# Second kept chunk per early adjacency row, held in idle parts of `y_acc` and `x_rows`, with ring, kept-slot and column-order bookkeeping adapted

A Trainium2 kernel in raw Bass, reviewed for correctness before it was run.

## The reference

~~~python
import numpy as np
import jax
import jax.numpy as jnp
def _softmax(x, axis=-1):
    return jax.nn.softmax(x, axis=axis)
def _gelu(x):
    return jax.nn.gelu(x, approximate=True)
def _silu(x):
    return jax.nn.silu(x)
def _sigmoid(x):
    return jax.nn.sigmoid(x)
def _layernorm(x, axis=-1, eps=1e-05):
    m = jnp.mean(x, axis=axis, keepdims=True)
    v = jnp.var(x, axis=axis, keepdims=True)
    return (x - m) / jnp.sqrt(v + eps)
def _scatter_add(tgt, idx, src, axis=0):
    return tgt.at[idx].add(src)
def _segment_sum(src, seg, n):
    return jax.ops.segment_sum(src, seg, n)
kernel_name = 'mk_adj_resnorm_d1_adj_r2_2c1de7'
def setup_inputs(seed: int=0):
    np.random.seed(seed)
    _w = jnp.asarray
    def _rec_inputs():
        import jax
        import jax.numpy as jnp
        _gk = jax.random.key(seed)
        x = -0.000929 + 1 * jax.random.normal(jax.random.fold_in(_gk, 1), (8192, 128), jnp.float32)
        _a = jax.random.bernoulli(jax.random.fold_in(_gk, 2), 0.000244141, (8192, 8192))
        _a = jnp.logical_or(_a, jnp.eye(8192, dtype=bool))
        _af = _a.astype(jnp.float32)
        _af = _af * jax.random.uniform(jax.random.fold_in(_gk, 3), (8192, 8192), jnp.float32, 0.05, 1)
        adj = _af
        return (x, adj)
    x, adj = _rec_inputs()
    def _L0_gnn_setup():
        import jax, jax.numpy as jnp
        import numpy as np
        N = 4096
        F_IN = 128
        F_OUT = 128
        key = jax.random.key(seed)
        k1, k2, k3, k4 = jax.random.split(key, 4)
        x = jax.random.normal(k1, (N, F_IN), dtype=jnp.float32)
        adjacency = jax.random.uniform(k2, (N, N), dtype=jnp.float32)
        W = jax.random.normal(k3, (F_OUT, F_IN), dtype=jnp.float32) * (1.0 / np.sqrt(F_IN))
        b = jax.random.normal(k4, (F_OUT,), dtype=jnp.float32) * 0.01
        return {'x': x, 'adjacency': adjacency, 'W': W, 'b': b}
    _L0_gnn_all = _L0_gnn_setup()
    _L0_gnn_in = {k: v for k, v in _L0_gnn_all.items() if k in ('W', 'b')}
    del _L0_gnn_all
    return {'x': x, 'adj': adj, 'L0_gnn_W': _L0_gnn_in['W'], 'L0_gnn_b': _L0_gnn_in['b']}
def reference(x, adj, L0_gnn_W, L0_gnn_b):
    import jax
    import jax.numpy as jnp
    def _L0_gnn_ref(x, adjacency, W, b):
        import jax, jax.numpy as jnp
        import numpy as np
        N = 4096
        F_IN = 128
        F_OUT = 128
        a_hat = adjacency + jnp.eye(adjacency.shape[0], dtype=adjacency.dtype)
        dinv = jnp.sum(a_hat, axis=1) ** (-0.5)
        a_norm = dinv[:, None] * a_hat * dinv[None, :]
        support = x @ W.T + b
        return a_norm @ support
    x = _layernorm(x + _L0_gnn_ref(x, adj, L0_gnn_W, L0_gnn_b), axis=-1)
    return x
_drawn_inputs = setup_inputs
def setup_inputs(seed=0):
    import zlib
    import numpy as np
    out = dict(_drawn_inputs(seed))
    spreads = {}
    factors = {'L0_gnn_b': 6.437}
    for name, (base, spread) in spreads.items():
        noise = np.random.default_rng([zlib.crc32(name.encode()), seed]).standard_normal(out[name].shape)
        drawn = base * np.exp(spread * noise) if base else spread * noise
        out[name] = jnp.asarray(drawn.astype(out[name].dtype))
    for name, factor in factors.items():
        out[name] = (out[name] * factor).astype(out[name].dtype)
    return out
~~~

## The kernel before

This version passed the check below.

~~~python
from contextlib import ExitStack
import concourse.bass as bass
from concourse import mybir
F32 = mybir.dt.float32
F32R = mybir.dt.float32r
BF16 = mybir.dt.bfloat16
ALU = mybir.AluOpType
ACT = mybir.ActivationFunctionType
AX_X = mybir.AxisListType.X
P = 128
T = 4
CH = T * P
U = 4
RING = U
RRING = 4
KEEP = 1
FIN = 4
V_LD = 2
V_R = 1
AHEAD = 2
LAG = 2
R_FIRST = 2
EPS = 1e-5
def runs(first, end):
    trips = max(end - first, 0) // U
    looped = trips if trips > 1 else 0
    return ([(first, looped)] if looped else []) + [(k, 0) for k in range(first + looped * U, end)]
def each(eng, spans, body):
    for base, trips in spans:
        if trips:
            with eng.Fori(0, trips) as q:
                for i in range(base, base + U):
                    body(i, q)
        else:
            body(base, 0)
def resnorm_gnn(nc, x, adj, W, b, out):
    N, F = x.shape
    G = N // CH
    assert F == P and tuple(adj.shape) == (N, N) and N % CH == 0 and G > 2 * U
    LAST = G - 1
    def unit_row(g):
        return g * g
    def unit_d(g):
        return g * g + g
    def unit_c(g):
        return g * g + g + 1
    def l_before(g):
        return g * (g - 1) // 2
    def summed_before(g):
        return g * (g + 1) // 2
    def r_ringed(g):
        return max(G - 1 - g - KEEP, 0)
    def r_kept(g):
        return min(G - 1 - g, KEEP)
    def r_ringed_before(g):
        return sum(r_ringed(h) for h in range(g))
    def r_shared_before(g):
        return sum(r_ringed(h) + r_kept(h) for h in range(1, g))
    def c_kept(g):
        return min(g, KEEP)
    def ring_row(g):
        return g * g - sum(c_kept(h) for h in range(g))
    def ring_c(g):
        return ring_row(g) + g + 1
    def ring_unit(r):
        g = max(h for h in range(G) if ring_row(h) <= r)
        k = r - ring_row(g)
        return g, k, unit_row(g) + k + (c_kept(g) if k > g else 0)
    def c_row(g, i, q):
        return g - 1 - i if i < c_kept(g) and isinstance(q, int) else q * U + (i - KEEP)
    x_g = x.rearrange("(g t p) f -> g p t f", p=P, t=T)
    out_g = out.rearrange("(g t p) f -> g p t f", p=P, t=T)
    def group(ap, g):
        return ap[g] if isinstance(g, int) else ap[bass.ds(g, 1)].rearrange("a p t f -> (a p) t f")
    def chunk(g, c):
        return adj[bass.ds(g * CH, CH), bass.ds(c * CH, CH)].rearrange("(t p) c -> p t c", p=P)
    with ExitStack() as ctx:
        def sb(name, shape, dtype=F32):
            return ctx.enter_context(nc.sbuf_tensor(name, shape, dtype))
        def sem(name):
            return ctx.enter_context(nc.semaphore(name))
        def bank(name, n):
            return ctx.enter_context(nc.psum_tensor(name, [P, n, CH], F32))
        ring = sb("ring", [P, RING, T, CH])
        r_ring = sb("r_ring", [P, RRING, T, CH])
        support = sb("support", [P, G, T, F])
        y_acc = sb("y_acc", [P, LAST, CH])
        a_hi = sb("a_hi", [P, T, CH], F32R)
        a_lo = sb("a_lo", [P, T, CH], F32R)
        l_hi = sb("l_hi", [P, 2, T, F], F32R)
        l_lo = sb("l_lo", [P, 2, T, F], F32R)
        d_hi = sb("d_hi", [P, T, F], F32R)
        d_lo = sb("d_lo", [P, T, F], F32R)
        unused_r = sb("unused_r", [P, T - V_R, CH], BF16)
        unused_ld = sb("unused_ld", [P, T - V_LD, CH], BF16)
        part = sb("part", [P, 2, T, G])
        row_sum = sb("row_sum", [P, 2, T])
        deg = sb("deg", [P, G, T])
        dinv = sb("dinv", [P, G, T])
        neg_half = sb("neg_half", [P, T])
        ident = sb("ident", [P, P])
        w_rows = sb("w_rows", [P, F])
        w_t = sb("w_t", [P, F])
        bias = sb("bias", [P, F])
        x_rows = sb("x_rows", [P, FIN, T, F])
        result = sb("result", [P, 2, T, F])
        flip = sb("flip", [P, 2, CH])
        kept = [sb(f"kept{d}", [P, d + 1, T, CH]) for d in range(1, KEEP + 1)]
        own_share = sb("own_share", [P, T, F])
        stats = sb("stats", [P, 2, T, 6])
        halves = sb("halves", [P, FIN, 3, T])
        diff_sq = sb("diff_sq", [P, T])
        m2_part = sb("m2_part", [P, T])
        var4 = sb("var4", [P, T])
        half_rstd = sb("half_rstd", [P, T])
        rstd = sb("rstd", [P, FIN, T])
        shift = sb("shift", [P, FIN, T])
        ps_t = bank("ps_t", T)
        ps_row = bank("ps_row", 1)
        ps_col = bank("ps_col", 2)
        ps_fin = bank("ps_fin", 1)
        const_in = sem("const_in")
        x_in = [sem(f"x_in{k}") for k in range(FIN)]
        ring_in = [sem(f"ring_in{k}") for k in range(RING)]
        r_in = [sem(f"r_in{k}") for k in range(RRING)]
        kept_in = [[sem(f"kept{d}_in{k}") for k in range(d + 1)] for d in range(1, KEEP + 1)]
        stored = [sem(f"stored{k}") for k in range(2)]
        zeroed = sem("zeroed")
        const_set = sem("const_set")
        wt_done = sem("wt_done")
        wt_copied = sem("wt_copied")
        xt_done = sem("xt_done")
        xt_copied = sem("xt_copied")
        sup_done = sem("sup_done")
        sup_copied = sem("sup_copied")
        trans_done = sem("trans_done")
        hi_done = sem("hi_done")
        lo_done = sem("lo_done")
        mm_done = sem("mm_done")
        ld_sum_v = sem("ld_sum_v")
        ld_sum_a = sem("ld_sum_a")
        r0_sum = sem("r0_sum")
        r_sum_v = sem("r_sum_v")
        r_sum_a = sem("r_sum_a")
        row_summed = sem("row_summed")
        deg_ready = sem("deg_ready")
        dinv_ready = sem("dinv_ready")
        ds_ready = sem("ds_ready")
        d_hi_ready = sem("d_hi_ready")
        d_lo_ready = sem("d_lo_ready")
        l_hi_ready = sem("l_hi_ready")
        l_lo_ready = sem("l_lo_ready")
        row_saved = sem("row_saved")
        col_added = sem("col_added")
        y_turned = sem("y_turned")
        pool_step = sem("pool_step")
        own_scaled = sem("own_scaled")
        base_ready = sem("base_ready")
        z_ready = sem("z_ready")
        stats_step = sem("stats_step")
        stats_ready = sem("stats_ready")
        scale_ready = sem("scale_ready")
        normed = sem("normed")
        block = ctx.enter_context(nc.Block())
        def early(g):
            return g <= LAST and r_ringed(g) + r_kept(g) + AHEAD > g - 1
        def r_with_c(g):
            return min(g - 1, r_ringed(g) + r_kept(g)) if g > 1 else R_FIRST
        def r_after_l(g):
            return min(r_with_c(g) + g, r_ringed(g) + r_kept(g))
        def total_first(g):
            return not early(g) or r_with_c(g) + g - 1 >= r_ringed(g) + r_kept(g)
        def rest_of_r(eng, g, ringed, with_kept):
            first = r_after_l(g)
            peeled = min(max(first, RRING), max(r_ringed(g), first))
            each(eng, [(k, 0) for k in range(first, min(peeled, r_ringed(g)))] + runs(peeled, r_ringed(g)), ringed)
            for m in range(max(first, r_ringed(g)), r_ringed(g) + r_kept(g)):
                with_kept(m - r_ringed(g) + 1)
        def ld_with_c(g, k):
            return [n for n in range(AHEAD) if max(g - AHEAD + n, 0) == k]
        def fin_row(i, q):
            return LAST if (isinstance(q, int) and i == 0) else c_row(LAST, i - 1, q)
        def ring_at(s0, i):
            return (s0 + i) % RING
        def ring_landed(eng, s0, i, q):
            eng.wait_ge(ring_in[ring_at(s0, i)], (q + ((s0 + i) // RING + 1)) * 16)
        def r_landed(eng, n0, i, q):
            eng.wait_ge(r_in[(n0 + i) % RRING], (q * (U // RRING) + ((n0 + i) // RRING + 1)) * 16)
        def kept_at(g, d):
            n = g % (d + 1)
            return kept[d - 1][:, n], kept_in[d - 1][n], (g // (d + 1) + 1) * 16
        @block.sync
        def _(sp):
            def load_ring(g, c, r0, i, q):
                if r0 + i >= RING:
                    h, k, last = ring_unit(r0 + i - RING)
                    if k <= h:
                        sp.wait_ge(ld_sum_v, q * U + (summed_before(h) + k + 1))
                        sp.wait_ge(ld_sum_a, q * U + (summed_before(h) + k + 1))
                    elif not isinstance(q, int):
                        sp.wait_ge(ld_sum_v, summed_before(h + 1))
                    sp.wait_ge(trans_done, (q * U + (last + 1)) * T)
                slot = ring_at(r0, i)
                sp.dma_start(ring[:, slot], chunk(g, c)).then_inc(ring_in[slot], 16)
            def load_ld(g):
                return lambda i, q: load_ring(g, q * U + i, ring_row(g), i, q)
            def load_c(g):
                def body(i, q):
                    if i >= c_kept(g):
                        load_ring(c_row(g, i, q), g, ring_c(g) - c_kept(g), i, q)
                return body
            def load_r(g):
                def body(i, q):
                    n0 = r_ringed_before(g)
                    if n0 + i >= RRING:
                        n = n0 + i - RRING
                        h = max(h for h in range(G) if r_ringed(h) and r_ringed_before(h) <= n)
                        count = (r_shared_before(h) if h else 0) + n - r_ringed_before(h) + 1
                        if h == 0:
                            sp.wait_ge(r0_sum, q * U + count)
                        else:
                            sp.wait_ge(r_sum_v, q * U + count)
                            sp.wait_ge(r_sum_a, q * U + count)
                    slot = (n0 + i) % RRING
                    sp.dma_start(r_ring[:, slot], chunk(g, q * U + (i + g + 1 + KEEP))).then_inc(r_in[slot], 16)
                return body
            def load_kept(g, d):
                to, landed, _ = kept_at(g, d)
                if g >= d + 1:
                    sp.wait_ge(trans_done, (unit_c(g - 1) + d) * T)
                sp.dma_start(to, chunk(g, g + d)).then_inc(landed, 16)
            sp.dma_start(w_rows[:], W).then_inc(const_in, 16)
            sp.dma_start(bias[:], b.rearrange("(a f) -> a f", a=1).to_broadcast([P, F])).then_inc(const_in, 16)
            load_ld(0)(0, 0)
            each(sp, [(k, 0) for k in range(RRING)] + runs(RRING, r_ringed(0)), load_r(0))
            for d in range(1, KEEP + 1):
                load_kept(0, d)
            def load_r_or_kept(g, m):
                if m < r_ringed(g):
                    load_r(g)(m, 0)
                elif m < r_ringed(g) + r_kept(g):
                    load_kept(g, m - r_ringed(g) + 1)
            for m in range(R_FIRST):
                load_r(1)(m, 0)
            for g in range(G):
                if g > 0 and early(g):
                    for k in range(g):
                        if k + AHEAD <= g:
                            load_ld(g)(k + AHEAD, 0)
                        load_r_or_kept(g, r_with_c(g) + k)
                    rest_of_r(sp, g, load_r(g), lambda d: load_kept(g, d))
                elif g > 0:
                    each(sp, [(k, 0) for k in range(1, min(g, RING))] + runs(RING, g), load_ld(g))
                    load_ld(g)(g, 0)
                if early(g + 1):
                    for k in range(g):
                        load_c(g)(k, 0)
                        if k < r_with_c(g + 1):
                            load_r_or_kept(g + 1, k)
                    for k in range(AHEAD):
                        load_ld(g + 1)(k, 0)
                elif g < LAST:
                    both = r_ringed(g + 1)
                    peeled = min(both, KEEP + RING)
                    each(sp, [(k, 0) for k in range(peeled)] + runs(peeled, both),
                         lambda i, q: (load_c(g)(i, q), load_r(g + 1)(i, q)))
                    hidden = g - AHEAD - KEEP
                    peeled = max(both, min(hidden, KEEP + RING))
                    each(sp, [(k, 0) for k in range(both, peeled)] + runs(peeled, hidden), load_c(g))
                    for d in range(1, r_kept(g + 1) + 1):
                        load_kept(g + 1, d)
                    for k in range(hidden, g):
                        load_c(g)(k, 0)
                    load_ld(g + 1)(0, 0)
                else:
                    each(sp, [(k, 0) for k in range(KEEP + RING)] + runs(KEEP + RING, g), load_c(g))
        @block.gpsimd
        def _(pool):
            nc.gpsimd.memset(ident[:], 0.0).then_inc(zeroed, 1)
            nc.gpsimd.memset(neg_half[:], -0.5).then_inc(const_set, 1)
            pool.wait_ge(zeroed, 1)
            nc.gpsimd.affine_select(out=ident[:], in_=ident[:], compare_op=ALU.not_equal, fill=1.0, base=0,
                                    pattern=[[-1, P]], channel_multiplier=1).then_inc(const_set, 1)
            pool.wait_ge(const_set, 2)
            for g in range(G):
                def stage_lo(i, q):
                    slot = (l_before(g) + i) % 2
                    pool.wait_ge(l_hi_ready, q * U + (l_before(g) + i + 1))
                    nc.gpsimd.tensor_tensor(l_lo[:, slot],
                                            support[:, bass.ds(q * U + i, 1)].rearrange("p a t f -> p (a t) f"),
                                            l_hi[:, slot].bitcast(F32), ALU.subtract).then_inc(l_lo_ready, 1)
                each(pool, runs(0, g), stage_lo)
                pool.wait_ge(deg_ready, g + 1)
                nc.gpsimd.tensor_tensor(dinv[:, g], deg[:, g], neg_half[:], ALU.pow).then_inc(dinv_ready, 1)
                pool.wait_ge(dinv_ready, g + 1)
                if g == 0:
                    pool.wait_ge(sup_copied, G)
                nc.gpsimd.tensor_tensor(support[:, g], support[:, g],
                                        dinv[:, g].unsqueeze(2).to_broadcast([P, T, F]), ALU.mult)\
                  .then_inc(ds_ready, 1)
            def prepare(e):
                slot = e % FIN
                rows = fin_row(e, 0)
                if e >= 1:
                    pool.wait_ge(base_ready, e)
                nc.gpsimd.tensor_tensor(own_share[:], support[:, rows],
                                        dinv[:, rows].unsqueeze(2).to_broadcast([P, T, F]),
                                        ALU.mult).then_inc(own_scaled, 1)
                pool.wait_ge(own_scaled, e + 1)
                pool.wait_ge(x_in[slot], ((G + e) // FIN + 1) * 16)
                nc.gpsimd.tensor_tensor(x_rows[:, slot], own_share[:], x_rows[:, slot], ALU.add)\
                  .then_inc(base_ready, 1)
            def scale(e):
                slot = e % FIN
                pool.wait_ge(stats_ready, e + 1)
                if e >= FIN:
                    pool.wait_ge(normed, e - FIN + 1)
                if e >= 1:
                    pool.wait_ge(scale_ready, 2 * e)
                nc.gpsimd.tensor_scalar(m2_part[:], halves[:, slot, 2], 4.0 / F, 4.0 * EPS, ALU.mult, ALU.add)\
                  .then_inc(pool_step, 1)
                nc.gpsimd.tensor_tensor(diff_sq[:], halves[:, slot, 1], halves[:, slot, 1], ALU.mult)\
                  .then_inc(pool_step, 1)
                pool.wait_ge(pool_step, 4 * e + 2)
                nc.gpsimd.tensor_tensor(var4[:], m2_part[:], diff_sq[:], ALU.add).then_inc(pool_step, 1)
                pool.wait_ge(pool_step, 4 * e + 3)
                nc.gpsimd.tensor_tensor(half_rstd[:], var4[:], neg_half[:], ALU.pow).then_inc(pool_step, 1)
                pool.wait_ge(pool_step, 4 * e + 4)
                nc.gpsimd.tensor_tensor(shift[:, slot], halves[:, slot, 0], half_rstd[:], ALU.mult)\
                  .then_inc(scale_ready, 1)
                nc.gpsimd.tensor_scalar(rstd[:, slot], half_rstd[:], 2.0, None, ALU.mult).then_inc(scale_ready, 1)
            pool.wait_ge(ds_ready, G)
            for e in range(2):
                prepare(e)
            for e in range(G):
                if e + 2 < G:
                    prepare(e + 2)
                scale(e)
        @block.scalar
        def _(act):
            def load_x(k, slot):
                act.dma_start(x_rows[:, slot], group(x_g, k)).then_inc(x_in[slot], 16)
            for k in range(FIN):
                load_x(k, k)
            act.wait_ge(wt_done, 1)
            nc.scalar.copy(w_t[:], ps_fin[:, 0, 0:F]).then_inc(wt_copied, 1)
            def copy_x(i, q, more):
                act.wait_ge(xt_done, q * U + i + 1)
                if i >= 2:
                    act.wait_ge(sup_done, q * U + (i - 1))
                nc.scalar.copy(flip[:, i % 2], ps_t[:, i % 2]).then_inc(xt_copied, 1)
                if more:
                    load_x(q * U + (i + FIN), i % FIN)
            def part_at(g, c, t):
                return part[:, g % 2, t, bass.ds(c, 1)]
            def sum_share(chunk_in, g, c, first, unused, summed, before, landed):
                def step(t):
                    if t == first:
                        if not isinstance(before, int) or before > 0:
                            act.wait_ge(summed, before)
                        landed()
                    done = nc.scalar.activation(unused[:, t - first], chunk_in[:, t], ACT.Copy,
                                                accum_out=part_at(g, c, t))
                    if t == T - 1:
                        done.then_inc(summed, 1)
                return [lambda t=t: step(t) for t in range(first, T)]
            def sum_ld(g, i, q):
                return sum_share(ring[:, ring_at(ring_row(g), i)], g, q * U + i, V_LD, unused_ld, ld_sum_a,
                                 q * U + (summed_before(g) + i), lambda: ring_landed(act, ring_row(g), i, q))
            def sum_r(g, i, q):
                n0 = r_ringed_before(g)
                return sum_share(r_ring[:, (n0 + i) % RRING], g, q * U + (i + g + 1 + KEEP), V_R, unused_r, r_sum_a,
                                 q * U + (r_shared_before(g) + i), lambda: r_landed(act, n0, i, q))
            def sum_kept(g, d):
                at, landed, value = kept_at(g, d)
                return sum_share(at, g, g + d, V_R, unused_r, r_sum_a, r_shared_before(g) + r_ringed(g) + d - 1,
                                 lambda: act.wait_ge(landed, value))
            each(act, [(0, 0), (1, 0)], lambda i, q: copy_x(i, q, True))
            for step in sum_ld(0, 0, 0):
                step()
            each(act, runs(2, G - FIN), lambda i, q: copy_x(i, q, True))
            for k in range(G - FIN, G):
                copy_x(k, 0, False)
            def stage_hi(g, i, q):
                if i + l_before(g) >= 2:
                    last = (unit_row(g) + i - 1) if i >= 2 else unit_d(g - 1)
                    act.wait_ge(mm_done, (q * U + last) * T)
                if i == 0:
                    act.wait_ge(ds_ready, g)
                nc.scalar.copy(l_hi[:, (l_before(g) + i) % 2],
                               support[:, bass.ds(q * U + i, 1)].rearrange("p a t f -> p (a t) f"))\
                  .then_inc(l_hi_ready, 1)
            def evac(s0, i, q, j):
                act.wait_ge(trans_done, (q * U + (s0 + i)) * T + (j + 1))
                if s0 + i >= 1:
                    act.wait_ge(mm_done, (q * U + (s0 + i - 1)) * T + (j + 1))
                nc.scalar.copy(a_hi[:, j], ps_t[:, j]).then_inc(hi_done, 1)
            def unit(s0, i, q, more=True, steps=()):
                steps = list(steps)
                for n, j in enumerate((2, 3, 0, 1)):
                    if n < 2 or more:
                        evac(s0, i + n // 2, q, j)
                    if n < len(steps) and steps[n]:
                        steps[n]()
                for step in steps[T:]:
                    step()
            def unit_l(g):
                def body(i, q):
                    unit(unit_row(g), i, q, True, [lambda: stage_hi(g, i + 1, q), *sum_ld(g, i + AHEAD, q)])
                return body
            def split_ds(g):
                act.wait_ge(ds_ready, g + 1)
                if g > 0:
                    act.wait_ge(mm_done, unit_row(g) * T)
                nc.scalar.copy(d_hi[:], support[:, g]).then_inc(d_hi_ready, 1)
            def sum_r_or_kept(g, m):
                if m < r_ringed(g):
                    return sum_r(g, m, 0)
                return sum_kept(g, m - r_ringed(g) + 1) if m < r_ringed(g) + r_kept(g) else []
            def run(steps):
                for step in steps:
                    step()
            evac(0, 0, 0, 0)
            evac(0, 0, 0, 1)
            for m in range(R_FIRST):
                run(sum_r(1, m, 0))
            for g in range(G):
                if g > 0 and early(g):
                    for k in range(g):
                        steps = [lambda: stage_hi(g, k + 1, 0)] if k + 1 < g else []
                        if k + AHEAD <= g:
                            steps += sum_ld(g, k + AHEAD, 0)
                        steps += sum_r_or_kept(g, r_with_c(g) + k)
                        if k == g - 1 and total_first(g):
                            steps = [None, None, lambda: split_ds(g)]
                        unit(unit_row(g), k, 0, True, steps)
                    rest_of_r(act, g, lambda i, q: run(sum_r(g, i, q)), lambda d: run(sum_kept(g, d)))
                elif g > 0:
                    each(act, runs(0, g - 1), unit_l(g))
                    unit(unit_row(g), g - 1, 0, True, [None, None, lambda: split_ds(g)])
                if not total_first(g):
                    split_ds(g)
                unit(unit_d(g), 0, 0)
                act.wait_ge(mm_done, (unit_d(g) + 1) * T)
                nc.scalar.copy(y_acc[:, g] if g < LAST else flip[:, 0], ps_row[:, 0]).then_inc(row_saved, 1)
                if g < LAST:
                    stage_hi(g + 1, 0, 0)
                if early(g + 1):
                    for k in range(g):
                        steps = sum_r_or_kept(g + 1, k) if k < r_with_c(g + 1) else []
                        for n in ld_with_c(g, k):
                            steps += sum_ld(g + 1, n, 0)
                        unit(unit_c(g), k, 0, True, steps)
                    if g == 0:
                        run(sum_ld(1, 0, 0) + sum_ld(1, 1, 0))
                elif g < LAST:
                    both = r_ringed(g + 1)
                    each(act, [(k, 0) for k in range(min(both, KEEP))] + runs(KEEP, both),
                         lambda i, q: unit(unit_c(g), i, q, True, sum_r(g + 1, i, q)))
                    hidden = g - AHEAD - KEEP
                    each(act, [(k, 0) for k in range(both, min(hidden, KEEP))] + runs(max(both, KEEP), hidden),
                         lambda i, q: unit(unit_c(g), i, q))
                    for n in range(KEEP):
                        steps = sum_kept(g + 1, n + 1) if n < r_kept(g + 1) else []
                        unit(unit_c(g), hidden + n, 0, True, steps)
                    for n in range(AHEAD):
                        unit(unit_c(g), hidden + KEEP + n, 0, True, sum_ld(g + 1, n, 0))
            def load_res(i, q):
                slot = i % FIN
                act.dma_start(x_rows[:, slot], group(x_g, fin_row(i, q))).then_inc(x_in[slot], 16)
            def norm(i, q, more):
                def step(t):
                    if t == 0:
                        act.wait_ge(scale_ready, q * (2 * U) + 2 * i + 2)
                        if i >= 2:
                            act.wait_ge(stored[i % 2], (q * (U // 2) + i // 2) * 16)
                    done = nc.scalar.activation(result[:, i % 2, t], x_rows[:, i % FIN, t], ACT.Identity,
                                                bias=shift[:, i % FIN, t:t + 1], scale=rstd[:, i % FIN, t:t + 1])
                    if t == T - 1:
                        done.then_inc(normed, 1)
                        act.wait_ge(normed, q * U + i + 1)
                        act.dma_start(group(out_g, fin_row(i, q)), result[:, i % 2]).then_inc(stored[i % 2], 16)
                        if more:
                            load_res(i + FIN, q)
                return [lambda t=t: step(t) for t in range(T)]
            for e in range(FIN):
                load_res(e, 0)
            s0 = unit_c(LAST)
            peeled = LAG + 1 + KEEP
            each(act, [(k, 0) for k in range(peeled)] + runs(peeled, LAST - 1),
                 lambda i, q: unit(s0, i, q, True, norm(i - LAG, q, True) if i >= LAG else ()))
            unit(s0, LAST - 1, 0, False, norm(LAST - 1 - LAG, 0, False))
            for e in range(LAST - LAG, G):
                run(norm(e, 0, False))
            for k in range(2):
                act.wait_ge(stored[k], G // 2 * 16)
        @block.vector
        def _(dve):
            def sum_ld(g, i, q):
                ring_landed(dve, ring_row(g), i, q)
                nc.vector.tensor_reduce(part[:, g % 2, 0:V_LD, bass.ds(q * U + i, 1)].rearrange("p t a -> p (t a)"),
                                        ring[:, ring_at(ring_row(g), i), 0:V_LD], AX_X, ALU.add).then_inc(ld_sum_v, 1)
            def sum_r(g):
                def body(i, q):
                    n0 = r_ringed_before(g)
                    r_landed(dve, n0, i, q)
                    share = V_R if g else T
                    nc.vector.tensor_reduce(
                        part[:, g % 2, 0:share, bass.ds(q * U + (i + g + 1 + KEEP), 1)].rearrange("p t a -> p (t a)"),
                        r_ring[:, (n0 + i) % RRING, 0:share], AX_X, ALU.add).then_inc(r_sum_v if g else r0_sum, 1)
                return body
            def sum_kept(g, d):
                at, landed, value = kept_at(g, d)
                dve.wait_ge(landed, value)
                share = V_R if g else T
                nc.vector.tensor_reduce(part[:, g % 2, 0:share, g + d], at[:, 0:share], AX_X, ALU.add)\
                  .then_inc(r_sum_v if g else r0_sum, 1)
            def lo(s0, i, q, j):
                dve.wait_ge(hi_done, (q * U + (s0 + i)) * T + (j + 1))
                nc.vector.tensor_tensor(a_lo[:, j], ps_t[:, j], a_hi[:, j].bitcast(F32), ALU.subtract)\
                  .then_inc(lo_done, 1)
            def unit(s0, i, q, more=True, after_2=None, after_3=None, after_0=None):
                lo(s0, i, q, 2)
                if after_2:
                    after_2()
                lo(s0, i, q, 3)
                if after_3:
                    after_3()
                if more:
                    lo(s0, i + 1, q, 0)
                if after_0:
                    after_0()
                if more:
                    lo(s0, i + 1, q, 1)
            def unit_l(g):
                def body(i, q):
                    unit(unit_row(g), i, q, True, lambda: sum_ld(g, i + AHEAD, q))
                return body
            def total(g):
                dve.wait_ge(ld_sum_v, summed_before(g + 1))
                dve.wait_ge(ld_sum_a, summed_before(g + 1))
                if g == 0:
                    dve.wait_ge(r0_sum, r_ringed(0) + r_kept(0))
                else:
                    dve.wait_ge(r_sum_v, r_shared_before(g + 1))
                    dve.wait_ge(r_sum_a, r_shared_before(g + 1))
                nc.vector.tensor_reduce(row_sum[:, g % 2], part[:, g % 2], AX_X, ALU.add).then_inc(row_summed, 1)
                dve.wait_ge(row_summed, g + 1)
                nc.vector.tensor_scalar(deg[:, g], row_sum[:, g % 2], 1.0, None, ALU.add).then_inc(deg_ready, 1)
            def split_ds(g):
                dve.wait_ge(d_hi_ready, g + 1)
                nc.vector.tensor_tensor(d_lo[:], support[:, g], d_hi[:].bitcast(F32), ALU.subtract)\
                  .then_inc(d_lo_ready, 1)
            def add_c(g):
                def body(i, q):
                    n = l_before(g) + i
                    dve.wait_ge(mm_done, (q * U + (unit_c(g) + i + 1)) * T)
                    rows = y_acc[:, bass.ds(c_row(g, i, q), 1)].rearrange("p a c -> p (a c)")
                    to = rows if g < LAST else flip[:, (i + 1) % 2]
                    nc.vector.tensor_tensor(to, rows, ps_col[:, n % 2], ALU.add).then_inc(col_added, 1)
                return body
            def add_bias(i, q):
                dve.wait_ge(sup_done, q * U + i + 1)
                nc.vector.tensor_tensor(support[:, bass.ds(q * U + i, 1)].rearrange("p a t f -> p (a t) f"),
                                        ps_t[:, 2 + i % 2].rearrange("p (t f) -> p t f", f=F),
                                        bias[:].unsqueeze(1).to_broadcast([P, T, F]), ALU.add)\
                  .then_inc(sup_copied, 1)
            def sum_r_or_kept(g, m):
                if m < r_ringed(g):
                    sum_r(g)(m, 0)
                elif m < r_ringed(g) + r_kept(g):
                    sum_kept(g, m - r_ringed(g) + 1)
            sum_ld(0, 0, 0)
            dve.wait_ge(const_in, 32)
            each(dve, runs(0, r_ringed(0)), lambda i, q: (sum_r(0)(i, q), add_bias(i, q)))
            for k in range(r_ringed(0), G):
                add_bias(k, 0)
            for d in range(1, KEEP + 1):
                sum_kept(0, d)
            lo(0, 0, 0, 0)
            lo(0, 0, 0, 1)
            for g in range(G):
                if g > 0 and early(g):
                    for k in range(g):
                        def sums():
                            if k + AHEAD <= g:
                                sum_ld(g, k + AHEAD, 0)
                            sum_r_or_kept(g, r_with_c(g) + k)
                        if k == g - 1 and total_first(g):
                            total(g)
                            unit(unit_row(g), k, 0, True, after_0=lambda: split_ds(g))
                        else:
                            unit(unit_row(g), k, 0, True, sums)
                    rest_of_r(dve, g, sum_r(g), lambda d: sum_kept(g, d))
                elif g > 0:
                    each(dve, runs(0, g - 1), unit_l(g))
                    total(g)
                    unit(unit_row(g), g - 1, 0, True, after_0=lambda: split_ds(g))
                if not total_first(g):
                    total(g)
                    if g == 0:
                        for m in range(R_FIRST):
                            sum_r(1)(m, 0)
                    split_ds(g)
                unit(unit_d(g), 0, 0)
                if g > 0:
                    dve.wait_ge(row_saved, g)
                    dve.wait_ge(col_added, l_before(g))
                if early(g + 1):
                    for k in range(g):
                        def sums():
                            if k < r_with_c(g + 1):
                                sum_r_or_kept(g + 1, k)
                            for n in ld_with_c(g, k):
                                sum_ld(g + 1, n, 0)
                        unit(unit_c(g), k, 0, True, sums)
                        add_c(g)(k, 0)
                    if g == 0:
                        for n in range(AHEAD):
                            sum_ld(1, n, 0)
                elif g < LAST:
                    both = r_ringed(g + 1)
                    each(dve, [(k, 0) for k in range(min(both, KEEP))] + runs(KEEP, both),
                         lambda i, q: (unit(unit_c(g), i, q, True, lambda: sum_r(g + 1)(i, q)), add_c(g)(i, q)))
                    hidden = g - AHEAD - KEEP
                    each(dve, [(k, 0) for k in range(both, min(hidden, KEEP))] + runs(max(both, KEEP), hidden),
                         lambda i, q: (unit(unit_c(g), i, q), add_c(g)(i, q)))
                    for n in range(KEEP):
                        unit(unit_c(g), hidden + n, 0, True,
                             (lambda: sum_kept(g + 1, n + 1)) if n < r_kept(g + 1) else None)
                        add_c(g)(hidden + n, 0)
                    for n in range(AHEAD):
                        unit(unit_c(g), hidden + KEEP + n, 0, True, lambda: sum_ld(g + 1, n, 0))
                        add_c(g)(hidden + KEEP + n, 0)
            def make_z(i, q, blocks=range(T)):
                e = q * U + i
                if 0 in blocks:
                    dve.wait_ge(base_ready, e + 1)
                    dve.wait_ge(y_turned, e + 1)
                for t in blocks:
                    d = dinv[:, bass.ds(fin_row(i, q), 1), t]
                    done = nc.vector.scalar_tensor_tensor(x_rows[:, i % FIN, t], ps_fin[:, 0, t * P:(t + 1) * P], d,
                                                          x_rows[:, i % FIN, t], ALU.mult, ALU.add)
                if T - 1 in blocks:
                    done.then_inc(z_ready, 1)
            def stats_z(i, q, blocks=range(T)):
                if 0 in blocks:
                    dve.wait_ge(z_ready, q * U + i + 1)
                for t in blocks:
                    done = nc.vector.bn_stats(stats[:, i % 2, t], x_rows[:, i % FIN, t])
                if T - 1 in blocks:
                    done.then_inc(stats_step, 1)
            def halve(i, q):
                slot = i % FIN
                dve.wait_ge(stats_step, q * U + i + 1)
                mean_e, mean_o = stats[:, i % 2, :, 1], stats[:, i % 2, :, 4]
                nc.vector.scalar_tensor_tensor(halves[:, slot, 0], mean_e, -1.0, mean_o, ALU.mult, ALU.subtract)
                nc.vector.tensor_tensor(halves[:, slot, 1], mean_e, mean_o, ALU.subtract)
                nc.vector.tensor_tensor(halves[:, slot, 2], stats[:, i % 2, :, 2], stats[:, i % 2, :, 5], ALU.add)\
                  .then_inc(stats_ready, 1)
            first, second = range(T // 2), range(T // 2, T)
            def last(i, q):
                unit(unit_c(LAST), i, q, i < LAST - 1,
                     (lambda: stats_z(i - 1, q, first)) if i >= 1 else None,
                     (lambda: stats_z(i - 1, q, second)) if i >= 1 else None,
                     lambda: ([halve(i - 1, q)] if i >= 1 else [], make_z(i, q, first)))
                make_z(i, q, second)
                if i >= 2:
                    dve.wait_ge(y_turned, q * U + i)
                add_c(LAST)(i, q)
            each(dve, [(k, 0) for k in range(KEEP + 1)] + runs(KEEP + 1, LAST - 1) + [(LAST - 1, 0)], last)
            stats_z(LAST - 1, 0)
            halve(LAST - 1, 0)
            make_z(LAST, 0)
            stats_z(LAST, 0)
            halve(LAST, 0)
        @block.tensor
        def _(pe):
            pe.wait_ge(const_in, 32)
            pe.wait_ge(const_set, 2)
            nc.tensor.transpose(ps_fin[:, 0, 0:F], w_rows[:], ident[:]).then_inc(wt_done, 1)
            def turn_x(i, q):
                slot = i % 2
                pe.wait_ge(x_in[i % FIN], (q + (i // FIN + 1)) * 16)
                if i >= 2:
                    pe.wait_ge(xt_copied, q * U + (i - 1))
                for t in range(T):
                    done = nc.tensor.transpose(ps_t[:, slot, t * P:(t + 1) * P], x_rows[:, i % FIN, t], ident[:])
                done.then_inc(xt_done, 1)
            def mul_x(i, q):
                slot = i % 2
                pe.wait_ge(xt_copied, q * U + i + 1)
                if i >= 2:
                    pe.wait_ge(sup_copied, q * U + (i - 1))
                for t in range(T):
                    to = ps_t[:, 2 + slot, t * F:(t + 1) * F]
                    done = nc.tensor.matmul(to, flip[:, slot, t * P:(t + 1) * P], w_t[:], start=True, stop=True)
                done.then_inc(sup_done, 1)
            turn_x(0, 0)
            pe.wait_ge(wt_copied, 1)
            each(pe, [(0, 0)] + [(k, 0) for k in range(1, 3)] + runs(3, G - 1),
                 lambda i, q: (turn_x(i + 1, q), mul_x(i, q)))
            mul_x(G - 1, 0)
            pe.wait_ge(sup_copied, G)
            def from_ring(r0, i, q):
                return ring[:, ring_at(r0, i)], lambda: ring_landed(pe, r0, i, q)
            def c_source(g, i, q):
                if i < c_kept(g) and isinstance(q, int):
                    at, landed, value = kept_at(g - 1 - i, i + 1)
                    return at, lambda: pe.wait_ge(landed, value)
                return from_ring(ring_c(g) - c_kept(g), i, q)
            def turn(source, j):
                at, landed = source
                if j == 0:
                    landed()
                for t in range(T):
                    done = nc.tensor.transpose(ps_t[:, j, t * P:(t + 1) * P], at[:, t, j * P:(j + 1) * P], ident[:])
                done.then_inc(trans_done, 1)
            def mul(s0, i, q, j, w_hi, w_lo, to, start, stop):
                pe.wait_ge(lo_done, (q * U + (s0 + i)) * T + (j + 1))
                nc.tensor.matmul(to, w_hi[:, j], a_hi[:, j], start=start, stop=False)
                nc.tensor.matmul(to, w_hi[:, j], a_lo[:, j], start=False, stop=False)
                nc.tensor.matmul(to, w_lo[:, j], a_hi[:, j], start=False, stop=stop).then_inc(mm_done, 1)
            def unit(s0, i, q, source, following, ready, w_hi, w_lo, to, opens, closes, between=None):
                turn(source, 2)
                ready()
                mul(s0, i, q, 0, w_hi, w_lo, to, opens, False)
                turn(source, 3)
                mul(s0, i, q, 1, w_hi, w_lo, to, False, False)
                if following:
                    turn(following, 0)
                if between:
                    between()
                mul(s0, i, q, 2, w_hi, w_lo, to, False, False)
                if following:
                    turn(following, 1)
                mul(s0, i, q, 3, w_hi, w_lo, to, False, closes)
            def unit_of_l(g):
                def body(i, q):
                    n = l_before(g) + i
                    def ready():
                        pe.wait_ge(l_lo_ready, q * U + (n + 1))
                        if i == 0:
                            pe.wait_ge(row_saved, g)
                    unit(unit_row(g), i, q, from_ring(ring_row(g), i, q), from_ring(ring_row(g), i + 1, q), ready,
                         l_hi[:, n % 2], l_lo[:, n % 2], ps_row[:, 0], i == 0, False)
                return body
            def turn_back(i, q):
                e = q * U + i
                if i == 0:
                    pe.wait_ge(row_saved, G)
                else:
                    pe.wait_ge(col_added, e + l_before(LAST))
                    pe.wait_ge(z_ready, e)
                for t in range(T):
                    done = nc.tensor.transpose(ps_fin[:, 0, t * P:(t + 1) * P],
                                               flip[:, i % 2, t * P:(t + 1) * P], ident[:])
                done.then_inc(y_turned, 1)
            def unit_of_c(g, more=True):
                def body(i, q):
                    n = l_before(g) + i
                    def ready():
                        if n >= 2:
                            pe.wait_ge(col_added, q * U + (n - 1))
                    unit(unit_c(g), i, q, c_source(g, i, q), c_source(g, i + 1, q) if more else None, ready,
                         d_hi, d_lo, ps_col[:, n % 2], True, True, (lambda: turn_back(i, q)) if g == LAST else None)
                return body
            turn(from_ring(0, 0, 0), 0)
            turn(from_ring(0, 0, 0), 1)
            for g in range(G):
                if g > 0:
                    each(pe, [(0, 0)] + runs(1, g), unit_of_l(g))
                unit(unit_d(g), 0, 0, from_ring(ring_row(g), g, 0), c_source(g, 0, 0),
                     lambda: pe.wait_ge(d_lo_ready, g + 1), d_hi, d_lo, ps_row[:, 0], g == 0, True)
                if g < LAST:
                    each(pe, [(k, 0) for k in range(c_kept(g))] + runs(KEEP, g), unit_of_c(g))
            each(pe, [(k, 0) for k in range(KEEP)] + runs(KEEP, LAST - 1), unit_of_c(LAST))
            unit_of_c(LAST, False)(LAST - 1, 0)
            turn_back(LAST, 0)
_INS = ['x', 'adj', 'L0_gnn_W', 'L0_gnn_b']
def kernel(**inputs):
    import numpy as _np
    import concourse.bacc as _bacc
    from concourse import mybir as _mybir
    from concourse.bass_utils import run_bass_kernel_spmd as _run
    nc = _bacc.Bacc("TRN2", target_bir_lowering=False, num_devices=1)
    arrays, args = {}, []
    for name in _INS:
        a = _np.ascontiguousarray(inputs[name])
        arrays[f"in_{name}_dram"] = a
        args.append(nc.dram_tensor(f"in_{name}_dram", a.shape, _mybir.dt.from_np(a.dtype), kind="ExternalInput").ap())
    x = arrays["in_x_dram"]
    args.append(nc.dram_tensor("out_0_dram", x.shape, _mybir.dt.from_np(x.dtype), kind="ExternalOutput").ap())
    resnorm_gnn(nc, *args)
    r = _run(nc, [arrays], core_ids=[0])
    return r.results[0]["out_0_dram"]
~~~

## The change

Each row group already keeps its first chunk right of the diagonal on chip, so that the later column pass need not load it from DRAM again. The change keeps a second chunk for the first `FAR_ROWS` = 6 rows, cutting the number of repeated adjacency loads. No new SBUF is taken: three rotating slots are laid over the late rows of `y_acc` and over `x_rows`, which are idle in that phase. The ring indices, kept counts and column order now follow `r_kept(g)` and `c_kept(g)` instead of the constant `KEEP`.

~~~diff
--- before.py
+++ after.py
@@ -13,8 +13,9 @@
 U = 4
 RING = U
 RRING = 4
 KEEP = 1
+FAR_ROWS = 6
 FIN = 4
 V_LD = 2
 V_R = 1
 AHEAD = 2
@@ -48,17 +49,17 @@
         return g * (g - 1) // 2
     def summed_before(g):
         return g * (g + 1) // 2
     def r_ringed(g):
-        return max(G - 1 - g - KEEP, 0)
+        return G - 1 - g - r_kept(g)
     def r_kept(g):
-        return min(G - 1 - g, KEEP)
+        return min(G - 1 - g, KEEP + (1 if g < FAR_ROWS else 0))
     def r_ringed_before(g):
         return sum(r_ringed(h) for h in range(g))
     def r_shared_before(g):
         return sum(r_ringed(h) + r_kept(h) for h in range(1, g))
     def c_kept(g):
-        return min(g, KEEP)
+        return sum(1 for h in range(g) if g - h <= r_kept(h))
     def ring_row(g):
         return g * g - sum(c_kept(h) for h in range(g))
     def ring_c(g):
         return ring_row(g) + g + 1
@@ -66,9 +67,9 @@
         g = max(h for h in range(G) if ring_row(h) <= r)
         k = r - ring_row(g)
         return g, k, unit_row(g) + k + (c_kept(g) if k > g else 0)
     def c_row(g, i, q):
-        return g - 1 - i if i < c_kept(g) and isinstance(q, int) else q * U + (i - KEEP)
+        return g - 1 - i if i < c_kept(g) and isinstance(q, int) else q * U + (i - c_kept(g))
     x_g = x.rearrange("(g t p) f -> g p t f", p=P, t=T)
     out_g = out.rearrange("(g t p) f -> g p t f", p=P, t=T)
     def group(ap, g):
         return ap[g] if isinstance(g, int) else ap[bass.ds(g, 1)].rearrange("a p t f -> (a p) t f")
@@ -104,9 +105,9 @@
         bias = sb("bias", [P, F])
         x_rows = sb("x_rows", [P, FIN, T, F])
         result = sb("result", [P, 2, T, F])
         flip = sb("flip", [P, 2, CH])
-        kept = [sb(f"kept{d}", [P, d + 1, T, CH]) for d in range(1, KEEP + 1)]
+        kept = sb("kept", [P, 2, T, CH])
         own_share = sb("own_share", [P, T, F])
         stats = sb("stats", [P, 2, T, 6])
         halves = sb("halves", [P, FIN, 3, T])
         diff_sq = sb("diff_sq", [P, T])
@@ -122,9 +123,10 @@
         const_in = sem("const_in")
         x_in = [sem(f"x_in{k}") for k in range(FIN)]
         ring_in = [sem(f"ring_in{k}") for k in range(RING)]
         r_in = [sem(f"r_in{k}") for k in range(RRING)]
-        kept_in = [[sem(f"kept{d}_in{k}") for k in range(d + 1)] for d in range(1, KEEP + 1)]
+        kept_in = [sem(f"kept_in{k}") for k in range(2)]
+        far_in = [sem(f"far_in{k}") for k in range(3)]
         stored = [sem(f"stored{k}") for k in range(2)]
         zeroed = sem("zeroed")
         const_set = sem("const_set")
         wt_done = sem("wt_done")
@@ -185,11 +187,14 @@
         def ring_landed(eng, s0, i, q):
             eng.wait_ge(ring_in[ring_at(s0, i)], (q + ((s0 + i) // RING + 1)) * 16)
         def r_landed(eng, n0, i, q):
             eng.wait_ge(r_in[(n0 + i) % RRING], (q * (U // RRING) + ((n0 + i) // RRING + 1)) * 16)
+        idle = LAST - 2 * T
+        assert KEEP == 1 and FAR_ROWS <= idle
+        far = [y_acc[:, idle:idle + T], y_acc[:, idle + T:LAST], x_rows[:].rearrange("p k t f -> p k (t f)")]
         def kept_at(g, d):
             n = g % (d + 1)
-            return kept[d - 1][:, n], kept_in[d - 1][n], (g // (d + 1) + 1) * 16
+            return (kept[:, n], kept_in[n], (g // 2 + 1) * 16) if d == 1 else (far[n], far_in[n], (g // 3 + 1) * 16)
         @block.sync
         def _(sp):
             def load_ring(g, c, r0, i, q):
                 if r0 + i >= RING:
@@ -221,20 +226,22 @@
                         else:
                             sp.wait_ge(r_sum_v, q * U + count)
                             sp.wait_ge(r_sum_a, q * U + count)
                     slot = (n0 + i) % RRING
-                    sp.dma_start(r_ring[:, slot], chunk(g, q * U + (i + g + 1 + KEEP))).then_inc(r_in[slot], 16)
+                    sp.dma_start(r_ring[:, slot], chunk(g, q * U + (i + g + 1 + r_kept(g)))).then_inc(r_in[slot], 16)
                 return body
             def load_kept(g, d):
                 to, landed, _ = kept_at(g, d)
                 if g >= d + 1:
                     sp.wait_ge(trans_done, (unit_c(g - 1) + d) * T)
+                if d == 2 and g == 2:
+                    sp.wait_ge(xt_done, G)
                 sp.dma_start(to, chunk(g, g + d)).then_inc(landed, 16)
             sp.dma_start(w_rows[:], W).then_inc(const_in, 16)
             sp.dma_start(bias[:], b.rearrange("(a f) -> a f", a=1).to_broadcast([P, F])).then_inc(const_in, 16)
             load_ld(0)(0, 0)
             each(sp, [(k, 0) for k in range(RRING)] + runs(RRING, r_ringed(0)), load_r(0))
-            for d in range(1, KEEP + 1):
+            for d in range(1, r_kept(0) + 1):
                 load_kept(0, d)
             def load_r_or_kept(g, m):
                 if m < r_ringed(g):
                     load_r(g)(m, 0)
@@ -368,9 +375,9 @@
                 return sum_share(ring[:, ring_at(ring_row(g), i)], g, q * U + i, V_LD, unused_ld, ld_sum_a,
                                  q * U + (summed_before(g) + i), lambda: ring_landed(act, ring_row(g), i, q))
             def sum_r(g, i, q):
                 n0 = r_ringed_before(g)
-                return sum_share(r_ring[:, (n0 + i) % RRING], g, q * U + (i + g + 1 + KEEP), V_R, unused_r, r_sum_a,
+                return sum_share(r_ring[:, (n0 + i) % RRING], g, q * U + (i + g + 1 + r_kept(g)), V_R, unused_r, r_sum_a,
                                  q * U + (r_shared_before(g) + i), lambda: r_landed(act, n0, i, q))
             def sum_kept(g, d):
                 at, landed, value = kept_at(g, d)
                 return sum_share(at, g, g + d, V_R, unused_r, r_sum_a, r_shared_before(g) + r_ringed(g) + d - 1,
@@ -505,9 +512,9 @@
                     n0 = r_ringed_before(g)
                     r_landed(dve, n0, i, q)
                     share = V_R if g else T
                     nc.vector.tensor_reduce(
-                        part[:, g % 2, 0:share, bass.ds(q * U + (i + g + 1 + KEEP), 1)].rearrange("p t a -> p (t a)"),
+                        part[:, g % 2, 0:share, bass.ds(q * U + (i + g + 1 + r_kept(g)), 1)].rearrange("p t a -> p (t a)"),
                         r_ring[:, (n0 + i) % RRING, 0:share], AX_X, ALU.add).then_inc(r_sum_v if g else r0_sum, 1)
                 return body
             def sum_kept(g, d):
                 at, landed, value = kept_at(g, d)
@@ -574,9 +581,9 @@
             dve.wait_ge(const_in, 32)
             each(dve, runs(0, r_ringed(0)), lambda i, q: (sum_r(0)(i, q), add_bias(i, q)))
             for k in range(r_ringed(0), G):
                 add_bias(k, 0)
-            for d in range(1, KEEP + 1):
+            for d in range(1, r_kept(0) + 1):
                 sum_kept(0, d)
             lo(0, 0, 0, 0)
             lo(0, 0, 0, 1)
             for g in range(G):
@@ -772,9 +779,9 @@
                     each(pe, [(0, 0)] + runs(1, g), unit_of_l(g))
                 unit(unit_d(g), 0, 0, from_ring(ring_row(g), g, 0), c_source(g, 0, 0),
                      lambda: pe.wait_ge(d_lo_ready, g + 1), d_hi, d_lo, ps_row[:, 0], g == 0, True)
                 if g < LAST:
-                    each(pe, [(k, 0) for k in range(c_kept(g))] + runs(KEEP, g), unit_of_c(g))
+                    each(pe, [(k, 0) for k in range(c_kept(g))] + runs(c_kept(g), g), unit_of_c(g))
             each(pe, [(k, 0) for k in range(KEEP)] + runs(KEEP, LAST - 1), unit_of_c(LAST))
             unit_of_c(LAST, False)(LAST - 1, 0)
             turn_back(LAST, 0)
 _INS = ['x', 'adj', 'L0_gnn_W', 'L0_gnn_b']
~~~

## The check

The check is the build for the chip, then a run in the instruction-level simulator with its race detector on. The run must end, and the outputs must be finite and agree with the reference within bounds. The ways it can end:

A. it passes
B. a data race: two accesses to the same memory (SBUF, PSUM or DRAM) that nothing orders, a PSUM bank conflict among them
C. a semaphore race: a wait that different increments can meet, or an increment or clear that is not ordered with a wait and can change what the wait sees
D. deadlock or hang: instructions wait on each other for ever, whether the build finds the cycle, the simulator stops, or the run times out
E. NaN or inf turns up in an output or on the way
F. wrong values: finite, but they differ from the reference by more than the check allows
G. a read of memory that was never written or still holds another tile's data, or an access out of bounds
H. the build refuses the kernel: no space, an operand or instruction that the hardware rules do not allow, or a check of the builder such as low-precision accumulation
I. the chip stops the program with an error

## The review, before the run

With N = 8192, G = 16 and LAST = 15. `r_kept` is 2 for rows 0–5, 1 for rows 6–14 and 0 for row 15. `r_ringed` is 13, 12, 11, 10, 9, 8, 8, 7, 6, … `c_kept` is 0, 1, then 2 for g = 2..7, then 1 for g = 8..15.

**Least trusted: loop bases still written with `KEEP`.** In the DVE's non-early branch, `runs(KEEP, both)` feeds `add_c`. With `c_kept` = 2, a looped trip at i = 1 would take the else branch of `c_row` and give row `q*U - 1`.
- `early(g)` reduces to 17 - g > g - 1, so it holds through g = 8. The non-early branch is therefore reached only for g = 8..14, where `c_kept` is 1.
- For g ≤ 7 the C units on ACT, DVE and SP are unrolled with q = 0.
- The PE now uses `runs(c_kept(g), g)`. The final pass keeps `KEEP`, and `c_kept(15)` is 1.

**Far slots over `y_acc`.** `idle` = 7, so far[0] is rows 7–10 (matrix rows 0 and 3) and far[1] is rows 11–14 (matrix rows 1 and 4).
- Their last readers are the transposes of C(5) and C(6).
- ACT first writes `y_acc[:, 7]` after D(7) and row 11 after D(11). By then it has waited on later `trans_done` values.
- `add_c` touches only rows 0–6 while the slots live.

**Far slot over `x_rows`.** far[2] serves matrix rows 2 and 5.
- `sp.wait_ge(xt_done, G)` covers all 16 `turn_x` calls, the only earlier readers. Each of those waited for its own `x_in`.
- Its last transposes are in C(7). `load_res` is issued by ACT only after D(15).
- The DVE and ACT sums of this slot reach ACT through `total`, `deg_ready` and `ds_ready`.

**Far slot reuse.** Slot g % 3 previously held row g - 3, used as column g - 1, C index 1. The wait `(unit_c(g - 1) + d) * T` with d = 2 covers all four turns of exactly that unit. Row 3 waits for 36, and unit 8 is C(2) index 1. Row sums of the old chunk precede it through `total` and `lo_done`.

**`far_in` counts.** `(g // 3 + 1) * 16` gives 16, 16, 16, 32, 32, 32. Each later increment follows every earlier wait. `kept_in` keeps its two-slot arithmetic.

**Ring order.** `ring_row` is 0, 1, 3, 6, 11, 18, … After C(2) the PE takes `from_ring(4, 2)`, index 6, which is L(3,0). It waits slot 2 for 32, the slot's second load. `ring_unit` skips `c_kept(g)` units for k > g, so its `trans_done` targets match. C(3) has one ringed unit, index 10, which SP loads from row 0.

**R ring and sums.**
- Row 0 has 13 ringed and 2 kept sums, and `total(0)` waits `r0_sum` for 15.
- Row 1 starts at n0 = 13; `load_r(1)(0)` waits `r0_sum` for 10. Its loop covers 4..11, then kept 1 and 2.
- Row 5 reaches m = 8 (kept 1) in its L units, and `rest_of_r` takes m = 9 (kept 2) on SP, ACT and DVE alike.
- `r_ringed + r_kept` is still 15 - g, so `r_with_c`, `r_after_l` and `total_first` are unchanged.
- `part` columns: 0..g from L and D, then the kept ones, then `i + g + 1 + r_kept(g)` up to 15. Every column is written.

**Deadlock.** New SP waits are on `xt_done`, met in the prologue, and on transposes of the previous column pass, whose inputs SP issued earlier. Fewer ringed C chunks let next-row loads wait on older units. For example, L(4,0) at index 11 waits on index 7, L(3,1).

**Column values.** `c_row` in `load_c`, `c_source` and `add_c` agree: for g = 7 the order is rows 6, 5, 0..4. Rows within one column are distinct, and `col_added` separates columns.

**Build and rules.** `kept` is still [P, 2, T, CH], so SBUF use does not grow, and three semaphores are added. Far views are [P, 4, 512] fp32, the shape of `chunk`. PSUM traffic and numerics are unchanged.

A 91%, B 3%, C 1%, D 2%, E 0.5%, F 1%, G 0.5%, H 0.8%, I 0.2%.

Forecast: A.

## The result

The version passed the check.

## Which parts matter

Each of these was run through the same check:

- the change without its part at lines 108 to 191 (from `kept = [sb(f"kept{d}", [P, d + 1, T, CH]) for d in range(1, KEEP + 1)]`) of the kernel before: was refused by the build ("IndexError: list index out of range /   line 193, in resnorm_gnn: @block.sync /   line 240, in _: load_kept(0, d)")
- the change without its part at lines 225 to 231 (from `sp.dma_start(r_ring[:, slot], chunk(g, q * U + (i + g + 1 + KEEP))).th`) of the kernel before: gave wrong values ("output 0 (8192, 128): relative error 2.802e-02 (under 2e-2 is asked for); farthest at (49, 90): 0.5525872707366943 for 1.3959118127822876")

## Why

The version passed with the race detector on. With G = 16, `r_kept` is 2 for rows 0–5, so the risk lies in three borrowed slots and in counts that used to be built from `KEEP`.

**Slots in `y_acc`.** `idle` is 15 - 8 = 7, so far[0] is rows 7–10 and far[1] is rows 11–14.
- far[0] serves matrix rows 0 and 3 and is last read by the transposes of C(5). far[1] serves rows 1 and 4 and is last read in C(6).
- ACT writes row 7 only after D(7) and row 11 only after D(11), through `act.wait_ge(mm_done, (unit_d(g) + 1) * T)`. Those matmuls follow the reads on the PE.
- The assert `FAR_ROWS <= idle` does not fully guard this placement. A value of 7 would pass it, and row 6 would then sit in far[0] until C(8), after ACT has written row 7 of `y_acc` following D(7) (not run).

**Slot in `x_rows`.** far[2] serves rows 2 and 5 and ends in C(7). `load_res` and `prepare` come after the last row.
- At the front, `sp.wait_ge(xt_done, G)` states the order.
- By reading, that order already exists. SP issues `load_kept(2, 1)` first, and it waits for `trans_done` of (3 + 1) * 4 = 16. The PE makes no such transpose before `pe.wait_ge(sup_copied, G)`, which follows every `turn_x`.

**Reuse of a slot.** `sp.wait_ge(trans_done, (unit_c(g - 1) + d) * T)` with g = 3, d = 2 asks for 36. That is the end of C(2) index 1, the unit that read row 0 from far[0]. By reading, this order too already exists here: SP issues `load_r(3)(9)` first, which waits for the row sum of ringed chunk 5 of row 3, and the DVE takes that sum after its L(3) units, whose transposes follow C(2). So the wait states the order, and a count one unit short would be hidden by the ring waits at this G (not run).

**Column numbers.** The loader, the ACT sum and the DVE sum must all use `i + g + 1 + r_kept(g)`.
- The run without the part at lines 225 to 231 put the loader back to `KEEP`. For row group 0 it would load columns 2..14, while the sums go to `part` columns 3..15.
- Column 2 then counts twice, once through the ring and once through kept d = 2, and column 15 is never summed. Every `part` entry is still written and every semaphore still counts right, so only degrees go wrong.
- The run gave "relative error 2.802e-02", farthest at row 49, which lies in group 0.
- That part also holds the `xt_done` wait, so the run reverts two edits at once. The column slip accounts for the wrong values. The run does not show that the wait is needed.

**Storage for d = 2.** Without the part that starts at line 108, `kept` has one entry and `load_kept(0, d)` with d = 2 indexes `kept[1]`, hence "IndexError: list index out of range". This shows the slots are needed, but not that the overlay is safe.

**PE units of C.** `runs(c_kept(g), g)` follows `range(c_kept(g))`. With `runs(KEEP, g)` left in place, unit 1 of C(2) to C(7) would be issued twice, adding four to `trans_done` and to `mm_done` each time (not run).

**Loops that keep `KEEP`.** `early(g)` holds through g = 8, so the looped branches on SP, ACT and DVE serve C(8) and later, where `c_kept` is 1. A larger `FAR_ROWS` or another G could break this (not run).

The evidence does not settle each slot wait by itself. Their sufficiency rests on the traces above and on the pass.

## On a chip

No chip run is shown. The code gives each far slot its own semaphore and waits for full multiples of 16, as the Trainium skill's page "DMA: Bandwidth & Descriptors" asks, but how these loads time against the compute on a chip is left open.

## The review in hindsight

The forecast was right. The step that decided it was the check of the loop bases that still say `KEEP`: "`early(g)` reduces to 17 - g > g - 1, so it holds through g = 8", which places every looped branch of the column pass where `c_kept` is 1. The slot lifetimes, with 36 for the first reuse of far[0], closed the overlay question.

One step was thin. "Every column is written" treats `part` as covered once each entry has a writer. It does not compare the column that `load_r` fetches with the column into which ACT and DVE put the sum. The run with the loader left at `KEEP` kept every entry written and still gave wrong values. Setting `chunk(g, q * U + (i + g + 1 + r_kept(g)))` beside the two `part` indices would have closed that point.

The review credits `sp.wait_ge(xt_done, G)` with the order on `x_rows`. That is sound, but the `trans_done` wait in `load_kept(2, 1)` already implies it through `sup_copied`.

## What to carry to other kernels

When a constant offset becomes a function of the row, compare the index in the loader with the index in every consumer. A loader left behind kept all counts and writes in order here and showed only as wrong values. When the number of kept buffers grows, check that every index into their list has an entry; here the build refused the version without the new storage. Give each reused DMA slot its own semaphore and wait for its full count, as the Trainium skill's page "DMA: Bandwidth & Descriptors" states.
